# A change to a kernel

A Trainium2 kernel in raw Bass for eight cores. Each change is traced through the code before it is run; then its result is given, and at the end why.

## The inputs

From the reference program:

~~~python
kernel_name = 'mk_macaron_d1_jaxref_2048_daf3ff'
def setup_inputs(seed: int = 0):
    np.random.seed(seed)
    _w = jnp.asarray
    def _L0_attn_setup():
        import jax, jax.numpy as jnp
        import numpy as np
        HIDDEN = 2048
        NUM_HEADS = 16
        HEAD_DIM = 128
        BLOCK_SIZE = 64
        NUM_ACTIVE_BLOCKS = 4
        NEG_INF = -1e+30
        def _block_diagonal_additive_mask(seq_len: int) -> jnp.ndarray:
            bandwidth = NUM_ACTIVE_BLOCKS // 2
            bid = jnp.arange(seq_len) // BLOCK_SIZE
            active = jnp.abs(bid[:, None] - bid[None, :]) <= bandwidth
            return jnp.where(active, 0.0, NEG_INF).astype(jnp.float32)
        key = jax.random.key(seed)
        k0, k1, k2, k3, k4 = jax.random.split(key, 5)
        B, S = (2, 2048)
        scale = 1.0 / np.sqrt(HIDDEN)
        return {'hidden_states': jax.random.normal(k0, (B, S, HIDDEN), dtype=jnp.float32), 'Wq': jax.random.normal(k1, (HIDDEN, NUM_HEADS * HEAD_DIM), dtype=jnp.float32) * scale, 'Wk': jax.random.normal(k2, (HIDDEN, NUM_HEADS * HEAD_DIM), dtype=jnp.float32) * scale, 'Wv': jax.random.normal(k3, (HIDDEN, NUM_HEADS * HEAD_DIM), dtype=jnp.float32) * scale, 'Wo': jax.random.normal(k4, (NUM_HEADS * HEAD_DIM, HIDDEN), dtype=jnp.float32) * scale}
    _L0_attn_in = _L0_attn_setup()
    def _L0_ffn_setup():
        import jax, jax.numpy as jnp
        import numpy as np
        B, S, D, K, R = (4, 2048, 2048, 8, 64)
        key = jax.random.key(seed)
        ks = jax.random.split(key, 7)
        x = jax.random.normal(ks[0], (B, S, D), dtype=jnp.float32)
        U = jax.random.normal(ks[1], (K, D, R), dtype=jnp.float32) * 0.02
        V = jax.random.normal(ks[2], (K, R, D), dtype=jnp.float32) * 0.02
        W1 = jax.random.normal(ks[3], (D, D), dtype=jnp.float32) * 0.02
        b1 = jnp.zeros((D,), dtype=jnp.float32)
        W2 = jax.random.normal(ks[4], (D, K), dtype=jnp.float32) * 0.02
        b2 = jnp.zeros((K,), dtype=jnp.float32)
        return {'x': x, 'U': U, 'V': V, 'W1': W1, 'b1': b1, 'W2': W2, 'b2': b2}
    _L0_ffn_in = _L0_ffn_setup()
    _d = {
        "L0_attn_hidden_states": _L0_attn_in["hidden_states"],
        "L0_attn_Wq": _L0_attn_in["Wq"],
        "L0_attn_Wk": _L0_attn_in["Wk"],
        "L0_attn_Wv": _L0_attn_in["Wv"],
        "L0_attn_Wo": _L0_attn_in["Wo"],
        "L0_ffn_U": _L0_ffn_in["U"],
        "L0_ffn_V": _L0_ffn_in["V"],
        "L0_ffn_W1": _L0_ffn_in["W1"],
        "L0_ffn_b1": _L0_ffn_in["b1"],
        "L0_ffn_W2": _L0_ffn_in["W2"],
        "L0_ffn_b2": _L0_ffn_in["b2"],
    }
    _x0 = _d["L0_attn_hidden_states"]
    _d["L0_attn_hidden_states"] = jax.random.normal(jax.random.fold_in(jax.random.key(seed), 1), (4, 4096, 2048), dtype=_x0.dtype)
    del _x0
    return _d
~~~

## The kernel

This version passes the check below. Parts that the changes do not touch are left out, as marked.

~~~python
from collections import deque
from contextlib import ExitStack
import numpy as np
import ml_dtypes
import concourse.bass as bass
import concourse.mybir as mybir
from concourse.bass_utils import run_bass_kernel_spmd
F32 = mybir.dt.float32
BF16 = mybir.dt.bfloat16
AF = mybir.ActivationFunctionType
ALU = mybir.AluOpType
AX = mybir.AxisListType
BF = ml_dtypes.bfloat16
D = 2048
NT = 17
NQ = 16
NEG = -1.0e30
EPS = 1e-5
QSCALE = float(128 ** -0.5)
GROUPS = [(0, 3), (3, 2), (5, 3), (8, 3), (11, 3), (14, 3)]
QGROUPS = [(0, 3), (3, 2), (5, 3), (8, 3), (11, 3), (14, 2)]
NG = 6
GROUP_OF = {t: g for g, (a, n) in enumerate(GROUPS) for t in range(a, a + n)}
PAIRS = 8
# ... lines 25 to 28 left out
        self.h, self.name, self.n, self.at, self.known = h, name, 0, {}, known
    def mark(self, key, by=1):
        self.n += by
        self.at[key] = self.n
        return self.h, by
# ... lines 34 to 37 left out
class Waiter:
    def __init__(self, e):
        self.e, self.seen = e, {}
    def wait_ge(self, sig, key):
        v = sig.of(key)
        if self.seen.get(sig.name, 0) < v:
            self.seen[sig.name] = v
            self.e.wait_ge(sig.h, v)
    def own(self, sig):
        if self.seen.get(sig.name, 0) < sig.n:
            self.seen[sig.name] = sig.n
            self.e.wait_ge(sig.h, sig.n)
def tiles(L, g):
    a, n = (GROUPS if L == "a" else QGROUPS)[g]
    return range(a, a + n)
def schedule():
    steps = []
    go = steps.append
# ... lines 56 to 61 left out
    tb = {"n": 0, "first": {}}
    hs = {"a": 0, "c": 0}
# ... lines 64 to 70 stand in the diff
    soft_at = [None]
    def load_x(t, w1=None):
# ... lines 73 to 89 stand in the diff
        hs[L] += 1
        go(("w1", L, g, e, i, before))
        logits(L)
        go(("relu", L, g, e, i, s))
        lg_late[L] = (g, e, s)
    def logits(L):
        if lg_late[L] is not None:
            g, e, s = lg_late[L]
            lg_late[L] = None
            go(("logits", L, g, e, s, soft_at[0]))
# ... lines 100 to 103 left out
    def vu(L, g, filler):
        ts = list(tiles(L, g))
        n = len(ts)
        held = []
        def z(t, i):
            s = zs[L]
            zs[L] += 1
            go(("z", L, g, t, i, s))
            return s
        def zturn(t, s):
            k = zts[L]
            zts[L] += 1
            go(("zturn", L, g, t, s, tb["n"], k))
            tb["n"] += 1
            return k
        for t in range(n):
            i, before = r(("dve_z", (L, g, t)))
            go(("v", L, g, t, i, before))
            if t == 0 and (L, g) not in soft:
                logits(L)
                softmax(L, g)
            held.append(z(t, i) if t < 2 else i)
        zT = [zturn(0, held[0])]
        if n == 3:
            held[2] = z(2, held[2])
        filler()
        for t in range(1, n):
            zT.append(zturn(t, held[t]))
        for t in range(n):
            for cg in range(4):
                i, before = r(("dve_u", (L, ts[t], cg)))
                go(("u", L, g, ts[t], cg, zT[t], i, before))
# ... lines 136 to 246 stand in the diff
    bank["at"] %= 4
    tb["first"]["attention"] = tb["n"]
# ... lines 249 to 260 left out
    for pr in range(PAIRS):
        for g in range(NG):
            work = [("k", 0), ("k", 1), ("q", 0), ("q", 1)]
            work += [("v", k) for k in range(GROUPS[g][1])]
            for n, (kind, k) in enumerate(work):
# ... lines 266 to 277 stand in the diff
                    elif pr == PAIRS - 1:
                        go(("load_wo", 0))
# ... lines 280 to 294 left out
    def wo(t, cg):
        i, before = r(("dve_x2", (t, cg)))
# ... lines 297 to 302 left out
    for cg in range(4):
# ... lines 304 to 314 left out
        for cg in range(4):
# ... lines 316 to 333 left out
    for cg in range(4):
# ... lines 335 to 342 left out
    where = {4: 0, 5: 1, 0: 0, 1: 1, 2: 0, 3: 1}
    def load_x2(t):
# ... lines 345 to 377 stand in the diff
                softmax("c", 4)
# ... lines 379 to 401 stand in the diff
                f()
        if g + 1 < 4:
            vu("c", g, lambda: w1("c", g + 1, 0))
        else:
            vu("c", g, lambda: logits("c"))
    return steps, xslot, where, tb["first"], units[0]
def emit(known):
# ... lines 409 to 421 stand in the diff
    didb = nc.dram_tensor("d_idb", [128, 128], BF16, kind="ExternalInput")
# ... lines 423 to 429 stand in the diff
    def at(name, off, cols, dt):
        return nc.alloc_sbuf_tensor_at(name, [128, cols], dt, offset=base + off)
# ... lines 432 to 434 left out
    def S(name):
        if name not in sigs:
            sigs[name] = Signal(ctx.enter_context(nc.semaphore(name)), name, known)
        return sigs[name]
    def view(t, off, *dims):
        return bass.AP(t, off, [[t.ap().ap[0][0], 128], *[list(d) for d in dims]])
# ... lines 441 to 450 stand in the diff
    xoff = [0, 12288, 20480, 32768, 45056, 57344]
    xn2T = [at(f"xn2T{g}", xoff[g], 16 * 128 * GROUPS[g][1], BF16) for g in range(NG)]
# ... lines 453 to 456 left out
    wS = {(n, s): at(f"w{n}S{s}", slab[s] + 8192 * j, 4096, BF16)
# ... lines 458 to 463 left out
    Wo = [at(f"Wo{s}", woff[s], 8192, BF16) for s in range(4)]
# ... lines 465 to 467 left out
    W1c = [at(f"W1c{s}", o, 8192, BF16) for s, o in enumerate((73728, 122880, 0, 16384))]
    Vc = at("Vc", 147456, 8192, BF16)
    Uc = at("Uc", 32768, 8192, BF16)
# ... lines 471 to 485 left out
    lnb = [tiny(f"lnb{s}", 24 * 3, F32) for s in range(2)]
    mvb = [tiny(f"mvb{s}", 6, F32) for s in range(2)]
    sdb = [tiny(f"sdb{s}", 9, F32) for s in range(2)]
# ... lines 489 to 499 left out
    V = {"a": Va, "c": Vc}
    U = {"a": Ua, "c": Uc}
    xnT = {"a": xnTa, "c": xnTc}
    xnb = {"a": xna, "c": xnc}
    hT = {"a": hTa, "c": hTc}
    zt = {"a": zta, "c": ztc}
    zTb = {"a": zTa, "c": zTc}
    def xbuf(L, t):
# ... lines 508 to 523 stand in the diff
    last_unit = {}
    unit_of = {}
    for st in steps:
# ... lines 527 to 529 left out
    last_v = {"a": {}, "c": {}}
    for st in steps:
        if st[0] == "v":
            last_v[st[1]][st[2]] = (st[1], st[2], st[3])
    soft_order = {L: [st[2] for st in steps if st[0] == "softmax" and st[1] == L] for L in "ac"}
    def o_stores(t):
# ... lines 536 to 541 stand in the diff
        sp = Waiter(e)
        for st in steps:
            kind = st[0]
            if kind == "load_x":
                _, t, s, before, w1 = st
                if before is not None:
                    sp.wait_ge(S("dve_xn"), ("ln2", before))
                    if before < NQ:
                        sp.wait_ge(S(f"x1_stored{s}"), before)
                if w1 is not None:
                    sp.wait_ge(S("w1_loaded_a" + ("lo0" if w1 == 0 else "lo1")), w1)
                e.dma_start(Xa[s][:, :], dx[t * 128:(t + 1) * 128, :]).then_inc(
                    *S(f"x_loaded{s}").mark(t, 16))
            elif kind == "store" and st[1] == "a":
                t = st[2]
                if t < NQ:
                    sp.wait_ge(S("dve_u"), ("a", t, 3))
                    s = xslot[("a", t)]
# ... lines 560 to 579 stand in the diff
                if u >= NP:
                    sp.wait_ge(S("pe_o"), u - NP)
# ... lines 582 to 584 left out
            elif kind == "store_o":
                _, u, pr, t = st
                sp.wait_ge(S("dve_o"), u)
                e.dma_start(od[t * 128:(t + 1) * 128, pr * 256:(pr + 1) * 256],
                            ost[u % 4][:, :]).then_inc(*S(f"o_stored{u % 4}").mark(u, 16))
            elif kind == "load_x2" or kind == "load_x1" and st[1] >= 5:
                _, t, s, before = st
                if before[0] == "proj":
                    sp.wait_ge(S("pe_proj"), before[1:])
# ... lines 594 to 628 left out
            elif kind == "store":
                t = st[2]
                s = xslot[("c", t)]
                sp.wait_ge(S("dve_u"), ("c", t, 3))
                e.dma_start(dy[t * 128:(t + 1) * 128, :], Xc[s][:, :]).then_inc(
                    *S(f"y_stored{s}").mark(t, 16))
        for t in range(NQ):
            sp.wait_ge(S(f"y_stored{xslot[('c', t)]}"), t)
    def gpsimd(e):
        gp = Waiter(e)
        for st in steps:
            kind = st[0]
# ... lines 641 to 678 stand in the diff
                gp.wait_ge(S(f"x1_stored{xslot[('a', t)]}"), t)
                e.dma_start(Xc[s][:, :], x1d[t * 128:(t + 1) * 128, :]).then_inc(
                    *S(f"x1_early{t}").mark(t, 16))
            elif kind == "load_wo":
# ... lines 683 to 689 stand in the diff
                if s == 0:
                    gp.wait_ge(S("pe_o"), n_units - 1)
                    for name, u in o_stores(NQ - 1):
# ... lines 693 to 705 stand in the diff
        def turn_bank(n):
            if n == tb_first["last"] or n == tb_first["last"] + 1:
                pe.wait_ge(S("act_p"), (n_units - 1, 1))
            elif n >= 2:
                pe.wait_ge(S("act_turned"), ("n", n - 2))
            pe.wait_ge(S("const_idb"), 0)
# ... lines 712 to 721 stand in the diff
                                         (n % 2) * 1024 + (j + 1) * 128],
                                      b[:, c * 128:(c + 1) * 128], idb[:, :])
                ins.then_inc(*S("pe_turned").mark(n))
                S("pe_turned").at[("xn", L, xn, half)] = S("pe_turned").n
            elif kind == "w1":
                _, L, g, e1, i, before = st
                w = len(tiles(L, g)) * 128
                if L == "a" and e1 < 4 and e1 % 4 >= 2:
                    pe.wait_ge(S("w1_loaded_ahi0"), 0)
                else:
# ... lines 732 to 738 stand in the diff
                                   W1[L][e1 // 4][:, c * 512 + (e1 % 4) * 128:
                                                  c * 512 + (e1 % 4 + 1) * 128],
                                   src[:, c * w:(c + 1) * w], start=(c == 0), stop=(c == 15))
                ins.then_inc(*S("pe_w1").mark((L, g, e1)))
            elif kind == "logits":
                _, L, g, e1, s, softmax_before = st
# ... lines 745 to 779 left out
            elif kind == "u":
                _, L, g, t, cg, k, i, before = st
                pe.wait_ge(S(f"u_loaded_{L}"), 0)
                pe.wait_ge(S("act_turned"), ("z", L, k))
# ... lines 784 to 788 left out
                ins.then_inc(*S("pe_u").mark((L, t, cg)))
                S("pe_u").at[("zT", L, k)] = S("pe_u").n
            elif kind == "proj":
                _, pk, pr, g, k, i, before = st
                s = pr % 2
                a, n = GROUPS[g] if pk != "q" else QGROUPS[g]
# ... lines 795 to 801 stand in the diff
                    if pk == "v":
# ... lines 803 to 811 left out
                ins.then_inc(*S("pe_proj").mark((pk, pr, g, k)))
                S("pe_proj").at[(pr, g)] = S("pe_proj").n
            elif kind == "scores":
                _, u, pr, t = st
# ... lines 816 to 851 left out
            elif kind == "wo":
                _, t, cg, i, before = st
# ... lines 854 to 856 left out
                pe.wait_ge(S(f"wo_loaded{cg}"), cg)
# ... lines 858 to 864 left out
                ins.then_inc(*S("pe_wo").mark((t, cg)))
    def vector(e):
        dve = Waiter(e)
# ... lines 868 to 904 stand in the diff
                n = len(tiles(L, g))
# ... lines 906 to 908 left out
                ch = S("dve_soft")
# ... lines 910 to 915 left out
                e.tensor_add(three(lgb), three(pL, col), view(B2b, 0, (0, n), (1, 8))).then_inc(
                    *S("dve_logits").mark((L, g)))
                dve.own(S("dve_logits"))
                e.tensor_reduce(m, three(lgb), AX.X, ALU.max).then_inc(*ch.mark("at"))
# ... lines 920 to 923 left out
                e.tensor_reduce(s, three(exb), AX.X, ALU.add).then_inc(*ch.mark("at"))
                dve.own(ch)
                e.reciprocal(r, s).then_inc(*ch.mark("at"))
                dve.own(ch)
                e.scalar_tensor_tensor(three(al), three(exb), 0.5, wide(8), ALU.mult,
                                       ALU.mult).then_inc(*ch.mark((L, g)))
            elif kind == "z":
                _, L, g, t, i, s = st
                dve.wait_ge(S("pe_v"), (L, g, t))
# ... lines 933 to 940 stand in the diff
                    *S("dve_z").mark((L, g, t)))
            elif kind == "u":
                _, L, g, t, cg, k, i, before = st
                dve.wait_ge(S("pe_u"), (L, t, cg))
# ... lines 945 to 951 stand in the diff
                    lo = h * 512 + (320 if half == 0 else 0)
                    e.memset(pS[64 * half:64 * half + 64, lo:lo + 64], NEG).then_inc(
# ... lines 954 to 956 left out
            elif kind == "proj" and st[1] == "q":
                _, pk, pr, g, k, i, before = st
                a, n = QGROUPS[g]
# ... lines 960 to 965 stand in the diff
                _, u, pr, t = st
# ... lines 967 to 969 left out
                e.reduce_max(a[:, 0:2], view(pS, c0, (512, 2), (1, w)), AX.X, negate=True).then_inc(
                    *S("dve_max").mark(u))
            elif kind == "values":
                _, u, pr, t = st
                a = att[u % 8]
                dve.wait_ge(S("act_p"), (u, 1))
                e.reciprocal(a[:, 4:6], a[:, 2:4]).then_inc(*S("dve_rs").mark(u))
# ... lines 977 to 983 left out
            elif kind == "wo":
                _, t, cg, i, before = st
                s = x2_slot[t]
                xs = Xc[s][:, cg * 512:(cg + 1) * 512]
                if t < 5:
                    dve.wait_ge(S(f"x1_early{t}"), t)
                else:
                    dve.wait_ge(S(f"xc_loaded{s}"), ("load_x1", t))
                dve.wait_ge(S("pe_wo"), (t, cg))
                e.tensor_add(xs, xs, R[i][:, :]).then_inc(*S("dve_x2").mark((t, cg)))
    def scalar(e):
        act = Waiter(e)
        for name, dst, src in (("b1", b1T, db1), ("b2", B2b, db2), ("idb", idb, didb)):
            e.dma_start(dst[:, :], src[:, :]).then_inc(*S("const_" + name).mark(0, 16))
# ... lines 998 to 1022 stand in the diff
            elif kind == "relu":
                _, L, g, e1, i, s = st
                w = len(tiles(L, g)) * 128
                act.wait_ge(S("pe_w1"), (L, g, e1))
# ... lines 1027 to 1031 left out
            elif kind == "softmax":
                _, L, g = st
# ... lines 1034 to 1037 left out
            elif kind == "zturn":
                _, L, g, t, s, n, k = st
                act.wait_ge(S("pe_turned"), n)
                if k >= 3:
                    act.wait_ge(S("pe_u"), ("zT", L, k - 3))
                e.copy(zTb[L][k % 3][:, :], pT[:, (n % 2) * 1024: (n % 2) * 1024 + 512]).then_inc(
                    *S("act_turned").mark(("n", n)))
                S("act_turned").at[("z", L, k)] = S("act_turned").n
            elif kind == "proj" and st[1] != "q":
                _, pk, pr, g, k, i, before = st
                a, n = GROUPS[g]
                w = n * 128
# ... lines 1050 to 1059 stand in the diff
                else:
                    t = a + k
                    e.copy(Vb[pr % 2][:, t * 256:(t + 1) * 256], R[i][:, 0:256]).then_inc(
                        *S("act_kv").mark((pk, pr, g, k)))
            elif kind == "scores":
                _, u, pr, t = st
# ... lines 1066 to 1077 left out
    x2_again = set()
    for st in steps:
# ... lines 1080 to 1084 left out
    for st in steps:
# ... lines 1086 to 1097 left out
    return emit(known)[0]
def _host_inputs(L0_attn_hidden_states, L0_attn_Wq, L0_attn_Wk, L0_attn_Wv,
# ... lines 1100 to 1114 stand in the diff
    b1t = np.ascontiguousarray(np.asarray(L0_ffn_b1, np.float32).reshape(16, 128).T)
    b2b = np.ascontiguousarray(
# ... lines 1117 to 1121 left out
    for core in range(8):
        b, half = core // 2, core % 2
# ... lines 1124 to 1137 left out
        b, half = core // 2, core % 2
# ... lines 1139 to 1141 left out
~~~

## The check

Each version is built for the chip and then run in the instruction-level simulator with its race detector on. The run must end, and the outputs must be finite and agree with the reference within bounds. A version can fail by a data race, a semaphore race, a deadlock, NaN or inf, wrong values, a read of memory that it has not written, or a refusal by the build. The simulator fills memory that was never written with NaN and refuses most reads of bytes that still belong to an earlier tile.

## Change 1, to the kernel above

~~~diff
--- before.py
+++ after.py
@@ -64,7 +64,7 @@
     zs = {"a": 0, "c": 0}
     zts = {"a": 0, "c": 0}
     xn = {"a": 0, "c": 0}
-    xs = deque((s, None) for s in range(7))
+    xs = deque((s, None) for s in range(8))
     xslot = {}
     lg_late = {"a": None, "c": None}
     soft = set()
@@ -73,17 +73,39 @@
         s, before = xs.popleft()
         xslot[("a", t)] = s
         go(("load_x", t, s, before, w1))
-    def ln_stats(k, L, ts, use):
-        go(("ln_stats", k, L, tuple(ts), use))
-    def ln_apply(k, L, i, t, use):
+    norms = [0]
+    held_norm = {}
+    def ln_stats(L, t, use):
+        k = norms[0] % 2
+        norms[0] += 1
+        held_norm[(use, t)] = k
+        go(("ln_stats", k, L, t, use))
+    def ln_apply(L, t, use):
         n = xn[L]
         xn[L] = n + 1
-        go(("ln_apply", k, L, i, t, use, n))
+        go(("ln_apply", held_norm[(use, t)], L, t, use, n))
+        if use == "ln2":
+            go(("store_xn2", t, n))
+            xs.append((xslot[("a", t)], t))
         return n
-    def ln_turn(L, n, dst, g, w, i, t, use):
+    def pe_turn(L, g, t, n, use):
+        ts = list(tiles(L, g))
         for half in range(2):
-            go(("ln_turn", L, n, half, dst, g, w, i, t, use, tb["n"]))
+            go(("ln_turn", L, n, half, g, len(ts), ts.index(t), t, use, tb["n"]))
             tb["n"] += 1
+    def dma_turn(L, g, t, n, use):
+        ts = list(tiles(L, g))
+        go(("dma_turn", L, n, g, len(ts), ts.index(t), t, use))
+    def norm_steps(L, ts, use, then=lambda t, n: None):
+        ts = list(ts)
+        out = [lambda: ln_stats(L, ts[0], use)]
+        for i, t in enumerate(ts):
+            def step(i=i, t=t):
+                if i + 1 < len(ts):
+                    ln_stats(L, ts[i + 1], use)
+                then(t, ln_apply(L, t, use))
+            out.append(step)
+        return out
     def w1(L, g, e):
         i, before = r(("act_h", (L, g, e)))
         s = hs[L]
@@ -136,111 +158,69 @@
             go(("store", L, ts[t]))
             if L == "c":
                 xc_free.append((xslot[("c", ts[t])], "y", ts[t]))
-    def ln2_do(g, i):
-        t = GROUPS[g][0] + i
-        n = ln_apply(1, "a", i, t, "ln2")
-        xs.append((xslot[("a", t)], t))
-        return n
-    def ln2_part(g):
-        n = GROUPS[g][1]
-        kept = {}
-        def begin():
-            ln_stats(1, "a", tiles("a", g), "ln2")
-            for i in range(min(2, n)):
-                kept[i] = ln2_do(g, i)
-        def one(i):
-            def run():
-                ln_turn("a", kept[i], "xn2s", g, n, i, GROUPS[g][0] + i, "ln2")
-                if i == n - 1:
-                    go(("store_xn2", g))
-                if i == 0 and n == 3:
-                    kept[2] = ln2_do(g, 2)
-            return run
-        return begin, [one(i) for i in range(n)]
-    def ln1_part(g):
-        n = GROUPS[g][1]
-        a = GROUPS[g][0]
-        kept = {}
-        def begin():
-            ln_stats(0, "a", tiles("a", g), "ln1")
-            for i in range(min(2, n)):
-                kept[i] = ln_apply(0, "a", i, a + i, "ln1")
-        def one(i):
-            def run():
-                ln_turn("a", kept[i], "xnT", g, n, i, a + i, "ln1")
-                if i == 0 and n == 3:
-                    kept[2] = ln_apply(0, "a", 2, a + 2, "ln1")
-            return run
-        return begin, [one(i) for i in range(n)]
     for t in range(3):
         load_x(t)
     go(("weights_a",))
-    for t in range(3, 7):
+    for t in range(3, 8):
         load_x(t, 0 if t < 5 else 1)
-    for i, t in enumerate(tiles("a", 0)):
-        ln_stats(i % 2, "a", [t], "ln1")
-        n = ln_apply(i % 2, "a", 0, t, "ln1")
-        ln_turn("a", n, "xnT", 0, 3, i, t, "ln1")
-    b1, t1 = ln1_part(1)
+    for t in tiles("a", 0):
+        ln_stats("a", t, "ln1")
+        pe_turn("a", 0, t, ln_apply("a", t, "ln1"), "ln1")
+    first = norm_steps("a", tiles("a", 1), "ln1", lambda t, n: turn1.append((t, n)))
+    turn1 = []
+    third = norm_steps("a", tiles("a", 2), "ln1", lambda t, n: dma_turn("a", 2, t, n, "ln1"))
     for s in range(4):
         for e in range(4 * s, 4 * s + 4):
             w1("a", 0, e)
-            if e == 0:
-                b1()
-            if e in (2, 3):
-                t1[e - 2]()
+            if s == 0 and e < 3:
+                first[e]()
+            if s == 0 and e >= 2:
+                t, n = turn1[e - 2]
+                pe_turn("a", 1, t, n, "ln1")
         for e in range(4 * s, 4 * s + 4):
             w1("a", 1, e)
             if e == 12:
                 softmax("a", 0)
-    vu("a", 0, lambda: None)
-    logits("a")
+            if s == 2:
+                third[e - 8]()
+    vu("a", 0, lambda: logits("a"))
     softmax("a", 1)
-    begin, turns = ln2_part(0)
-    begin()
-    for f in turns:
-        f()
-    load_x(7)
-    begin1, turns1 = ln1_part(2)
-    begin1()
     vu("a", 1, lambda: None)
-    for f in turns1:
-        f()
     w1("a", 2, 0)
     for g in range(2, NG):
         hooks = {}
-        b2, t2 = ln2_part(g - 1)
-        hooks[0] = [b2]
-        for i, f in enumerate(t2):
-            hooks.setdefault(5 + i, []).append(f)
+        def hook(e, f):
+            hooks.setdefault(e, []).append(f)
+        before = list(range(0, 5)) if g == 2 else list(tiles("a", g - 1))
+        for i, f in enumerate(norm_steps("a", before, "ln2")):
+            hook(i + 1, f)
         if g + 1 < NG:
-            b1, t1 = ln1_part(g + 1)
             def more_x(g=g):
                 for t in tiles("a", g + 1):
                     if ("a", t) not in xslot:
                         load_x(t)
-            hooks.setdefault(7, []).append(more_x)
-            hooks.setdefault(8, []).append(b1)
-            for i, f in enumerate(t1):
-                hooks.setdefault(12 + i, []).append(f)
+            hook(len(before) + 1, more_x)
+            for i, f in enumerate(norm_steps("a", tiles("a", g + 1), "ln1",
+                                             lambda t, n, g=g: dma_turn("a", g + 1, t, n, "ln1"))):
+                hook(11 + i, f)
         else:
-            hooks.setdefault(8, []).append(lambda: go(("slabs", 0)))
+            hook(8, lambda: go(("slabs", 0)))
             for e, gs in ((4, (0,)), (8, (1, 2)), (12, (3,))):
-                hooks.setdefault(e, []).append(
-                    lambda gs=gs, e=e: [go(("load_xn2T", q, e - 1)) for q in gs])
-        for f in hooks.pop(0, []):
-            f()
+                hook(e, lambda gs=gs, e=e: [go(("load_xn2T", t, e - 1))
+                                            for q in gs for t in tiles("a", q)])
         for e in range(1, 16):
             w1("a", g, e)
             for f in hooks.pop(e, []):
                 f()
+        assert not hooks
         if g + 1 < NG:
             vu("a", g, lambda: w1("a", g + 1, 0))
         else:
-            go(("load_xn2T", 4, 15))
+            for t in tiles("a", 4):
+                go(("load_xn2T", t, 15))
             vu("a", g, lambda: logits("a"))
-    begin, turns = ln2_part(NG - 1)
-    begin()
+    tail = norm_steps("a", tiles("a", NG - 1), "ln2")
+    tail[0]()
     events = {}
     slot = [0]
     bank["of"] = 4
@@ -266,12 +246,14 @@
                 i, before = r(("dve_q" if kind == "q" else "act_kv", (kind, pr, g, k)))
                 go(("proj", kind, pr, g, k, i, before))
                 if pr == 0 and g == 0:
-                    if n >= 4:
-                        turns[n - 4]()
+                    if n == 0:
+                        go(("mask",))
+                    if n in (0, 1, 2):
+                        tail[n + 1]()
                     if n == 6:
-                        go(("mask",))
                         go(("slabs", 1))
-                        go(("load_xn2T", 5, None))
+                        for t in tiles("a", NG - 1):
+                            go(("load_xn2T", t, None))
                 if n == 0 and g == 0:
                     if 0 < pr < PAIRS - 1:
                         go(("slabs", pr + 1))
@@ -345,33 +327,16 @@
         s, *before = xc_free.popleft()
         xslot[("c", t)] = s
         go(("load_x2", t, s, tuple(before)))
-    def ln3_part(g):
-        n = QGROUPS[g][1]
-        a = QGROUPS[g][0]
-        kept = {}
-        def begin():
-            ln_stats(0, "c", tiles("c", g), "ln3")
-            for i in range(min(2, n)):
-                kept[i] = ln_apply(0, "c", i, a + i, "ln3")
-        def one(i):
-            def run():
-                ln_turn("c", kept[i], "xnT", g, n, i, a + i, "ln3")
-                if i == 0 and n == 3:
-                    kept[2] = ln_apply(0, "c", 2, a + 2, "ln3")
-            return run
-        return begin, [one(i) for i in range(n)]
-    begin, turns = ln3_part(4)
-    begin()
-    for f in turns:
+    def ln3(g, turn):
+        return norm_steps("c", tiles("c", g), "ln3", lambda t, n: turn("c", g, t, n, "ln3"))
+    for f in ln3(4, pe_turn):
         f()
+    ln35, ln30 = ln3(5, dma_turn), ln3(0, dma_turn)
     for s in range(4):
         for e in range(4 * s, 4 * s + 4):
             w1("c", 4, e)
-            if e == 0:
-                b5, t5 = ln3_part(5)
-                b5()
-            if e in (2, 3):
-                t5[e - 2]()
+            if e < 3:
+                ln35[e]()
         for e in range(4 * s, 4 * s + 4):
             w1("c", 5, e)
             if e == 12:
@@ -379,23 +344,20 @@
             if e == 3:
                 for t in tiles("c", 0):
                     load_x2(t)
-            if e == 8:
-                b0, t0 = ln3_part(0)
-                b0()
+            if 8 <= e < 12:
+                ln30[e - 8]()
     vu("c", 4, lambda: None)
     logits("c")
     softmax("c", 5)
-    vu("c", 5, lambda: [f() for f in t0])
+    vu("c", 5, lambda: None)
     w1("c", 0, 0)
     for g in range(0, 4):
         hooks = {}
         if g + 1 < 4:
             for t in tiles("c", g + 1):
                 load_x2(t)
-            b1, t1 = ln3_part(g + 1)
-            hooks[5] = [b1]
-            for i, f in enumerate(t1):
-                hooks[10 + 2 * i] = [f]
+            for i, f in enumerate(ln3(g + 1, dma_turn)):
+                hooks[5 + i] = [f]
         for e in range(1, 16):
             w1("c", g, e)
             for f in hooks.pop(e, []):
@@ -409,13 +371,13 @@
     nc = bass.Bass("TRN2", target_bir_lowering=False)
     steps, xslot, where, tb_first, n_units = schedule()
     dx = nc.dram_tensor("x", [NT * 128, D], F32, kind="ExternalInput")
-    dw1 = nc.dram_tensor("w1", [D, D], F32, kind="ExternalInput")
-    dwq = nc.dram_tensor("wq", [D, D], F32, kind="ExternalInput")
-    dwk = nc.dram_tensor("wk", [D, D], F32, kind="ExternalInput")
-    dwv = nc.dram_tensor("wv", [D, D], F32, kind="ExternalInput")
-    dwo = nc.dram_tensor("wo", [D, D], F32, kind="ExternalInput")
-    dvf = nc.dram_tensor("vflat", [D, 512], F32, kind="ExternalInput")
-    duf = nc.dram_tensor("uflat", [512, D], F32, kind="ExternalInput")
+    dw1 = nc.dram_tensor("w1", [512, 8192], F32, kind="ExternalInput")
+    dwq = nc.dram_tensor("wq", [1024, 4096], F32, kind="ExternalInput")
+    dwk = nc.dram_tensor("wk", [1024, 4096], F32, kind="ExternalInput")
+    dwv = nc.dram_tensor("wv", [1024, 4096], F32, kind="ExternalInput")
+    dwo = nc.dram_tensor("wo", [512, 8192], F32, kind="ExternalInput")
+    dvf = nc.dram_tensor("vflat", [128, 8192], F32, kind="ExternalInput")
+    duf = nc.dram_tensor("uflat", [128, 8192], F32, kind="ExternalInput")
     dw2 = nc.dram_tensor("w2p", [128, 128], F32, kind="ExternalInput")
     db1 = nc.dram_tensor("b1t", [128, 16], F32, kind="ExternalInput")
     db2 = nc.dram_tensor("b2b", [128, 8], F32, kind="ExternalInput")
@@ -423,7 +385,7 @@
     dy = nc.dram_tensor("y", [NQ * 128, D], F32, kind="ExternalOutput")
     x1d = nc.dram_tensor("x1d", [NQ * 128, D], F32, kind="Internal")
     x2d = nc.dram_tensor("x2d", [NQ * 128, D], F32, kind="Internal")
-    xn2d = nc.dram_tensor("xn2d", [128, 16 * NT * 128], BF16, kind="Internal")
+    xn2d = nc.dram_tensor("xn2d", [NT * 128, D], BF16, kind="Internal")
     od = nc.dram_tensor("od", [NQ * 128, D], BF16, kind="Internal")
     ctx = ExitStack()
     base = (nc.sbuf_base + 31) // 32 * 32
@@ -441,10 +403,10 @@
     W1a = [at(f"W1a{s}", 16384 * s, 8192, BF16) for s in range(4)]
     Va = at("Va", 65536, 8192, BF16)
     Ua = at("Ua", 81920, 8192, BF16)
-    Xa = [at(f"Xa{s}", 98304 + 8192 * s, D, F32) for s in range(7)]
+    xaoff = [98304, 147456, 114688, 122880, 131072, 139264, 106496, 180224]
+    Xa = [at(f"Xa{s}", o, D, F32) for s, o in enumerate(xaoff)]
     xnTa = [at(f"xnTa{s}", 155648 + 12288 * s, 16 * 384, BF16) for s in range(2)]
-    xn2s = at("xn2s", 180224, 16 * 384, BF16)
-    xna = [at(f"xna{s}", 192512 + 4096 * s, D, BF16) for s in range(2)]
+    xna = [at(f"xna{s}", 188416 + 4096 * s, D, BF16) for s in range(3)]
     hTa = [at(f"hTa{s}", 200704 + 768 * s, 384, BF16) for s in range(3)]
     zta = [at(f"zta{s}", 203008 + 1024 * s, 512, BF16) for s in range(2)]
     zTa = [at(f"zTa{s}", 205056 + 1024 * s, 512, BF16) for s in range(3)]
@@ -508,16 +470,8 @@
         return X[L][xslot[(L, t)]]
     def xnt(L, g):
         return xnT[L][g % 2] if L == "a" else xnT[L][where[g]]
-    def w_cols(dram, col0, width):
-        n = dram.shape[1]
-        return bass.AP(dram, col0, [[n, 128], [128 * n, 16], [1, width]])
-    def w_rows(dram, row0):
-        return bass.AP(dram, row0 * D, [[D, 128], [128 * D, 4], [1, D]])
-    def xn2_rows(g):
-        a, n = GROUPS[g]
-        return bass.AP(xn2d, a * 128, [[16 * NT * 128, 128], [NT * 128, 16], [1, n * 128]])
-    def wcol(t, off, width):
-        return view(t, off, (512, 16), (1, width))
+    def block(dram, i):
+        return dram[i * 128:(i + 1) * 128, :]
     def unit(t):
         j0 = 1 if t == 0 else 0
         return j0, j0 * 128, 384 - j0 * 128
@@ -536,6 +490,22 @@
         u = unit_of[(PAIRS - 1, t)]
         return [(f"o_stored{v % 4}", v) for v in range(u - 3, u + 1)]
     before_c = {0: 4, 1: 5, 2: 0, 3: 1}
+    xn_size = {"a": 3, "c": 2}
+    xn_goes = {}
+    for st in steps:
+        if st[0] == "ln_turn":
+            xn_goes[(st[1], st[2])] = ("pe_turned", ("xn", st[1], st[2], 1))
+        elif st[0] == "dma_turn":
+            xn_goes[(st[1], st[2])] = (f"xn_turned_{st[1]}{st[2] % xn_size[st[1]]}", st[2])
+        elif st[0] == "store_xn2":
+            xn_goes[("a", st[2])] = (f"xn2_stored{st[2] % 3}", st[2])
+    turned = {}
+    for st in steps:
+        if st[0] == "ln_turn":
+            turned[(st[8], st[7])] = ("act_turned", (st[8], st[7], 1))
+        elif st[0] == "dma_turn":
+            turned[(st[7], st[6])] = xn_goes[(st[1], st[2])]
+    xn2_of = {st[1]: st[2] for st in steps if st[0] == "store_xn2"}
     def w1_key(e):
         return ("lo" if e % 4 < 2 else "hi", e // 4)
     def sync(e):
@@ -560,20 +530,36 @@
                     e.dma_start(x1d[t * 128:(t + 1) * 128, :], Xa[s][:, :]).then_inc(
                         *S(f"x1_stored{s}").mark(t, 16))
             elif kind == "store_xn2":
-                g = st[1]
+                _, t, n = st
+                sp.wait_ge(S("dve_xn"), ("ln2", t))
+                e.dma_start(xn2d[t * 128:(t + 1) * 128, :], xna[n % 3][:, :]).then_inc(
+                    *S(f"xn2_stored{n % 3}").mark(n, 16))
+            elif kind == "dma_turn":
+                _, L, n, g, w, i, t, use = st
+                sp.wait_ge(S("dve_xn"), (use, t))
+                if L == "a":
+                    sp.wait_ge(S("pe_v"), last_v["a"][g - 2])
+                elif g in before_c:
+                    sp.wait_ge(S("pe_v"), last_v["c"][before_c[g]])
+                else:
+                    sp.wait_ge(S("pe_proj"), (PAIRS - 1, 5))
+                z = xn_size[L]
+                e.dma_start_transpose(view(xnt(L, g), i * 128, (128 * w, 16), (1, 128)),
+                                      xnb[L][n % z][:, :]).then_inc(
+                    *S(f"xn_turned_{L}{n % z}").mark(n, 16))
+            elif kind == "load_xn2T":
+                _, t, after = st
+                g = GROUP_OF[t]
                 a, n = GROUPS[g]
-                sp.wait_ge(S("act_turned"), ("ln2", a + n - 1, 1))
-                e.dma_start(bass.AP(xn2d, a * 128, [[16 * NT * 128, 128], [NT * 128, 16],
-                                                    [1, n * 128]]),
-                            view(xn2s, 0, (n * 128, 16), (1, n * 128))).then_inc(
-                    *S(f"xn2_stored{g}").mark(g, 16))
-            elif kind == "load_xn2T" and st[2] is not None:
-                _, g, after = st
-                a, n = GROUPS[g]
-                sp.wait_ge(S("pe_w1"), ("a", NG - 1, after))
-                sp.wait_ge(S(f"xn2_stored{g}"), g)
-                e.dma_start(view(xn2T[g], 0, (n * 128, 16), (1, n * 128)),
-                            xn2_rows(g)).then_inc(*S(f"xn2T_loaded{g}").mark(g, 16))
+                if after is None:
+                    sp.wait_ge(S("pe_v"), last_v["a"][NG - 1])
+                    sp.wait_ge(S("pe_w1"), ("a", NG - 1, 15))
+                else:
+                    sp.wait_ge(S("pe_w1"), ("a", NG - 1, after))
+                sp.wait_ge(S(f"xn2_stored{xn2_of[t] % 3}"), xn2_of[t])
+                e.dma_start_transpose(view(xn2T[g], (t - a) * 128, (n * 128, 16), (1, 128)),
+                                      xn2d[t * 128:(t + 1) * 128, :]).then_inc(
+                    *S(f"xn2T_loaded{t}").mark(t, 16))
             elif kind == "scores":
                 _, u, pr, t = st
                 sp.wait_ge(S("act_p"), (u, 1))
@@ -641,38 +627,29 @@
             if kind == "weights_a":
                 for h, name in enumerate(("lo", "hi")):
                     e.dma_start(view(W1a[0], h * 256, (512, 16), (1, 256)),
-                                w_cols(dw1, h * 256, 256)).then_inc(
+                                bass.AP(dw1, h * 256, [[8192, 128], [512, 16], [1, 256]])).then_inc(
                         *S(f"w1_loaded_a{name}0").mark(0, 16))
                 e.dma_start(W2b[:, :], dw2[:, :]).then_inc(*S("w2_loaded").mark(0, 16))
                 for s in range(1, 4):
-                    e.dma_start(wcol(W1a[s], 0, 512), w_cols(dw1, s * 512, 512)).then_inc(
+                    e.dma_start(W1a[s][:, :], block(dw1, s)).then_inc(
                         *S(f"w1_loaded_alo{s}").mark(s, 16))
-                e.dma_start(wcol(Va, 0, 512), w_cols(dvf, 0, 512)).then_inc(
+                e.dma_start(Va[:, :], dvf[:, :]).then_inc(
                     *S("v_loaded_a").mark(0, 16))
-                e.dma_start(view(Ua, 0, (D, 4), (1, D)), w_rows(duf, 0)).then_inc(
+                e.dma_start(Ua[:, :], duf[:, :]).then_inc(
                     *S("u_loaded_a").mark(0, 16))
             elif kind == "slabs":
                 pr = st[1]
                 s = pr % 2
                 if pr < 2:
-                    for t in ((10, 11, 12) if pr == 0 else (14, 15, 16)):
+                    for t in ((11, 12, 13) if pr == 0 else (10, 14, 16)):
                         if t < NQ:
                             gp.wait_ge(S(f"x1_stored{xslot[('a', t)]}"), t)
                         gp.wait_ge(S("dve_xn"), ("ln2", t))
                 else:
                     gp.wait_ge(S("pe_proj"), (pr - 2, NG - 1))
                 for n, src in (("k", dwk), ("q", dwq), ("v", dwv)):
-                    e.dma_start(view(wS[(n, s)], 0, (256, 16), (1, 256)),
-                                w_cols(src, pr * 256, 256)).then_inc(
+                    e.dma_start(wS[(n, s)][:, :], block(src, pr)).then_inc(
                         *S(f"slab_{n}{s}").mark(pr, 16))
-            elif kind == "load_xn2T" and st[2] is None:
-                g = st[1]
-                n = GROUPS[g][1]
-                gp.wait_ge(S("pe_v"), last_v["a"][NG - 1])
-                gp.wait_ge(S("pe_w1"), ("a", NG - 1, 15))
-                gp.wait_ge(S(f"xn2_stored{g}"), g)
-                e.dma_start(view(xn2T[g], 0, (n * 128, 16), (1, n * 128)),
-                            xn2_rows(g)).then_inc(*S(f"xn2T_loaded{g}").mark(g, 16))
             elif kind == "load_x1" and st[1] < 5:
                 _, t, s, before = st
                 gp.wait_ge(S("pe_proj"), before[1:])
@@ -683,7 +660,7 @@
                 cg = st[1]
                 gp.wait_ge(S("pe_proj"), (PAIRS - 2, 5) if cg == 0 else
                            (PAIRS - 1, {1: 1, 2: 2, 3: 4}[cg]))
-                e.dma_start(wcol(Wo[cg], 0, 512), w_cols(dwo, cg * 512, 512)).then_inc(
+                e.dma_start(Wo[cg][:, :], block(dwo, cg)).then_inc(
                     *S(f"wo_loaded{cg}").mark(cg, 16))
             elif kind == "load_w1c":
                 s = st[1]
@@ -693,13 +670,13 @@
                         gp.wait_ge(S(name), u)
                 else:
                     gp.wait_ge(S("pe_wo"), (NQ - 1, s - 1))
-                e.dma_start(wcol(W1c[s], 0, 512), w_cols(dw1, s * 512, 512)).then_inc(
+                e.dma_start(W1c[s][:, :], block(dw1, s)).then_inc(
                     *S(f"w1_loaded_clo{s}").mark(s, 16))
             elif kind == "weights_c":
                 gp.wait_ge(S("pe_wo"), (NQ - 1, 3))
-                e.dma_start(wcol(Vc, 0, 512), w_cols(dvf, 0, 512)).then_inc(
+                e.dma_start(Vc[:, :], dvf[:, :]).then_inc(
                     *S("v_loaded_c").mark(0, 16))
-                e.dma_start(view(Uc, 0, (D, 4), (1, D)), w_rows(duf, 0)).then_inc(
+                e.dma_start(Uc[:, :], duf[:, :]).then_inc(
                     *S("u_loaded_c").mark(0, 16))
     def tensor(e):
         pe = Waiter(e)
@@ -712,10 +689,10 @@
         for st in steps:
             kind = st[0]
             if kind == "ln_turn":
-                _, L, xn, half, dst, g, w, i, t, use, n = st
+                _, L, xn, half, g, w, i, t, use, n = st
                 turn_bank(n)
                 pe.wait_ge(S("dve_xn"), (use, t))
-                b = xnb[L][xn % 2]
+                b = xnb[L][xn % xn_size[L]]
                 for j in range(8):
                     c = half * 8 + j
                     ins = e.transpose(pT[:, (n % 2) * 1024 + j * 128:
@@ -732,7 +709,9 @@
                     pe.wait_ge(S(f"w1_loaded_{L}lo{e1 // 4}"), e1 // 4)
                 if before is not None:
                     pe.wait_ge(S(before[0]), before[1])
-                pe.wait_ge(S("act_turned"), ("ln1" if L == "a" else "ln3", tiles(L, g)[-1], 1))
+                for t in tiles(L, g):
+                    name, key = turned[("ln1" if L == "a" else "ln3", t)]
+                    pe.wait_ge(S(name), key)
                 src = xnt(L, g)
                 for c in range(16):
                     ins = e.matmul(R[i][:, 0:w],
@@ -795,7 +774,8 @@
                 sw = GROUPS[g][1] * 128
                 w = n * 128
                 pe.wait_ge(S(f"slab_{pk}{s}"), pr)
-                pe.wait_ge(S(f"xn2T_loaded{g}"), g)
+                for t in ((a + k,) if pk == "v" else range(a, a + n)):
+                    pe.wait_ge(S(f"xn2T_loaded{t}"), t)
                 pe.wait_ge(S(before[0]), before[1])
                 ws = wS[(pk, s)]
                 for c in range(16):
@@ -868,37 +848,35 @@
         for st in steps:
             kind = st[0]
             if kind == "ln_stats":
-                _, k, L, ts, use = st
-                n = len(ts)
+                _, k, L, t, use = st
                 ch = S("dve_ln")
-                lns, mv, sd = lnb[k], mvb[k], sdb[k]
-                for i, t in enumerate(ts):
-                    if use == "ln1":
-                        dve.wait_ge(S(f"x_loaded{xslot[(L, t)]}"), t)
-                    elif use == "ln3" and ("load_x2", t) in x2_again:
-                        dve.wait_ge(S(f"xc_loaded{xslot[(L, t)]}"), ("load_x2", t))
-                    elif use == "ln3":
-                        dve.wait_ge(S("dve_x2"), (t, 3))
-                    else:
-                        dve.wait_ge(S("dve_u"), ("a", t, 3))
-                    for j in range(4):
-                        e.bn_stats(lns[:, i * 24 + j * 6: i * 24 + j * 6 + 6],
-                                   xbuf(L, t)[:, j * 512:(j + 1) * 512]).then_inc(*ch.mark("at"))
-                    dve.own(ch)
-                    e.bn_aggr(mv[:, 2 * i:2 * i + 2], lns[:, i * 24:(i + 1) * 24]).then_inc(
-                        *ch.mark("at"))
+                if use == "ln1":
+                    dve.wait_ge(S(f"x_loaded{xslot[(L, t)]}"), t)
+                elif use == "ln3" and ("load_x2", t) in x2_again:
+                    dve.wait_ge(S(f"xc_loaded{xslot[(L, t)]}"), ("load_x2", t))
+                elif use == "ln3":
+                    dve.wait_ge(S("dve_x2"), (t, 3))
+                else:
+                    dve.wait_ge(S("dve_u"), ("a", t, 3))
+                for j in range(4):
+                    e.bn_stats(lnb[k][:, j * 6: j * 6 + 6],
+                               xbuf(L, t)[:, j * 512:(j + 1) * 512]).then_inc(*ch.mark("at"))
                 dve.own(ch)
-                e.tensor_scalar_add(sd[:, 0:n], view(mv, 1, (2, n)), EPS).then_inc(
-                    *S("dve_var").mark((use, ts[0])))
-                dve.wait_ge(S("act_root"), (use, ts[0]))
-                e.reciprocal(sd[:, 6:6 + n], sd[:, 3:3 + n]).then_inc(*ch.mark((use, ts[0])))
+                e.bn_aggr(mvb[k][:, 0:2], lnb[k][:, 0:24]).then_inc(*ch.mark("at"))
+                dve.own(ch)
+                e.tensor_scalar_add(sdb[k][:, 0:1], mvb[k][:, 1:2], EPS).then_inc(
+                    *S("dve_var").mark((use, t)))
             elif kind == "ln_apply":
-                _, k, L, i, t, use, xn = st
+                _, k, L, t, use, xn = st
+                dve.wait_ge(S("act_root"), (use, t))
+                e.reciprocal(sdb[k][:, 2:3], sdb[k][:, 1:2]).then_inc(*S("dve_ln").mark((use, t)))
                 dve.own(S("dve_ln"))
-                if xn >= 2:
-                    dve.wait_ge(S("pe_turned"), ("xn", L, xn - 2, 1))
-                e.tensor_scalar(xnb[L][xn % 2][:, :], xbuf(L, t)[:, :], mvb[k][:, 2 * i:2 * i + 1],
-                                sdb[k][:, 6 + i:7 + i], ALU.subtract, ALU.mult).then_inc(
+                z = xn_size[L]
+                if xn >= z:
+                    name, key = xn_goes[(L, xn - z)]
+                    dve.wait_ge(S(name), key)
+                e.tensor_scalar(xnb[L][xn % z][:, :], xbuf(L, t)[:, :], mvb[k][:, 0:1],
+                                sdb[k][:, 2:3], ALU.subtract, ALU.mult).then_inc(
                     *S("dve_xn").mark((use, t)))
             elif kind == "softmax":
                 _, L, g = st
@@ -933,8 +911,6 @@
                 dve.wait_ge(S("dve_soft"), (L, g))
                 if s >= 2:
                     dve.wait_ge(S("pe_turned"), ("z", L, s - 2))
-                elif L == "c":
-                    dve.wait_ge(S("pe_turned"), ("xn", "c", 1, 1))
                 e.tensor_mul(view(zt[L][s % 2], 0, (64, 8), (1, 64)),
                              view(R[i], 0, (64, 8), (1, 64)),
                              view(alb[g % 2], t * 8, (1, 8), (0, 64))).then_inc(
@@ -945,7 +921,7 @@
                 xs = xbuf(L, t)[:, cg * 512:(cg + 1) * 512]
                 e.tensor_add(xs, xs, R[i][:, :]).then_inc(*S("dve_u").mark((L, t, cg)))
             elif kind == "mask":
-                n = tb_first["attention"] + 5
+                n = tb_first["attention"] - 1
                 dve.wait_ge(S("act_turned"), ("n", n))
                 for q in range(4):
                     h, half = q // 2, q % 2
@@ -960,6 +936,9 @@
                 o = k * NQ * 128 + a * 128
                 w = n * 128
                 dve.wait_ge(S("pe_proj"), (pk, pr, g, k))
+                if pr == 1:
+                    for t in (14, 15, 16):
+                        dve.wait_ge(S(f"xn2_stored{xn2_of[t] % 3}"), xn2_of[t])
                 e.tensor_scalar_mul(Qb[pr % 2][:, o:o + w], R[i][:, 0:w], QSCALE).then_inc(
                     *S("dve_q").mark((pk, pr, g, k)))
             elif kind == "scores":
@@ -998,25 +977,14 @@
         for st in steps:
             kind = st[0]
             if kind == "ln_stats":
-                _, k, L, ts, use = st
-                n = len(ts)
-                act.wait_ge(S("dve_var"), (use, ts[0]))
-                e.activation(sdb[k][:, 3:3 + n], sdb[k][:, 0:n], AF.Sqrt).then_inc(
-                    *S("act_root").mark((use, ts[0])))
+                _, k, L, t, use = st
+                act.wait_ge(S("dve_var"), (use, t))
+                e.activation(sdb[k][:, 1:2], sdb[k][:, 0:1], AF.Sqrt).then_inc(
+                    *S("act_root").mark((use, t)))
             elif kind == "ln_turn":
-                _, L, xn, half, dst, g, w, i, t, use, n = st
+                _, L, xn, half, g, w, i, t, use, n = st
                 act.wait_ge(S("pe_turned"), n)
-                if dst == "xnT":
-                    out = xnt(L, g)
-                    if L == "a" and g >= 2:
-                        act.wait_ge(S("pe_v"), last_v["a"][g - 2])
-                    if L == "c" and g in before_c:
-                        act.wait_ge(S("pe_v"), last_v["c"][before_c[g]])
-                else:
-                    out = xn2s
-                    if g:
-                        act.wait_ge(S(f"xn2_stored{g - 1}"), g - 1)
-                e.copy(view(out, half * 8 * 128 * w + i * 128, (128 * w, 8), (1, 128)),
+                e.copy(view(xnt(L, g), half * 8 * 128 * w + i * 128, (128 * w, 8), (1, 128)),
                        view(pT, (n % 2) * 1024, (128, 8), (1, 128))).then_inc(
                     *S("act_turned").mark(("n", n)))
                 S("act_turned").at[(use, t, half)] = S("act_turned").n
@@ -1050,10 +1018,13 @@
                 act.wait_ge(S("pe_proj"), (pk, pr, g, k))
                 if pk == "k":
                     if pr == 0:
-                        act.wait_ge(S(f"x1_stored{xslot[('a', 13)]}"), 13)
-                        act.wait_ge(S("dve_xn"), ("ln2", 13))
-                    else:
-                        act.wait_ge(S("xn2_stored5"), 5)
+                        act.wait_ge(S(f"x1_stored{xslot[('a', 9)]}"), 9)
+                        act.wait_ge(S("dve_xn"), ("ln2", 9))
+                    elif pr == 1:
+                        act.wait_ge(S(f"x1_stored{xslot[('a', 15)]}"), 15)
+                        act.wait_ge(S("dve_xn"), ("ln2", 15))
+                        for t in (14, 15, 16):
+                            act.wait_ge(S(f"xn2_stored{xn2_of[t] % 3}"), xn2_of[t])
                     o = k * NT * 128 + a * 128
                     e.copy(Kb[pr % 2][:, o:o + w], R[i][:, 0:w]).then_inc(
                         *S("act_kv").mark((pk, pr, g, k)))
@@ -1100,15 +1071,17 @@
                  L0_attn_Wo, L0_ffn_U, L0_ffn_V, L0_ffn_W1, L0_ffn_b1,
                  L0_ffn_W2, L0_ffn_b2):
     x = np.asarray(L0_attn_hidden_states, dtype=np.float32)
-    w1 = np.ascontiguousarray(np.asarray(L0_ffn_W1, dtype=np.float32))
-    wq = np.ascontiguousarray(np.asarray(L0_attn_Wq, dtype=np.float32))
-    wk = np.ascontiguousarray(np.asarray(L0_attn_Wk, dtype=np.float32))
-    wv = np.ascontiguousarray(np.asarray(L0_attn_Wv, dtype=np.float32))
-    wo = np.ascontiguousarray(np.asarray(L0_attn_Wo, dtype=np.float32))
+    def runs(w, n):
+        w = np.asarray(w, dtype=np.float32).reshape(16, 128, n, D // n)
+        return np.ascontiguousarray(w.transpose(2, 1, 0, 3).reshape(n * 128, 16 * (D // n)))
+    w1, wo = runs(L0_ffn_W1, 4), runs(L0_attn_Wo, 4)
+    wq, wk, wv = runs(L0_attn_Wq, 8), runs(L0_attn_Wk, 8), runs(L0_attn_Wv, 8)
     U = np.asarray(L0_ffn_U, dtype=np.float32)
     V = np.asarray(L0_ffn_V, dtype=np.float32)
-    vflat = np.ascontiguousarray(V.transpose(2, 0, 1).reshape(D, 512))
-    uflat = np.ascontiguousarray(U.transpose(0, 2, 1).reshape(512, D))
+    vflat = np.ascontiguousarray(
+        V.transpose(2, 0, 1).reshape(16, 128, 512).transpose(1, 0, 2).reshape(128, 8192))
+    uflat = np.ascontiguousarray(
+        U.transpose(0, 2, 1).reshape(4, 128, D).transpose(1, 0, 2).reshape(128, 4 * D))
     W2 = np.asarray(L0_ffn_W2, dtype=np.float32)
     w2p = np.ascontiguousarray(
         W2.reshape(16, 128, 8).transpose(1, 0, 2).reshape(128, 128))
~~~

### Trace

**Step 1. Hunks in order.**
- `xs` goes from 7 to 8 entries, giving an eighth Xa slot.
- Norm helpers are rewritten: one tile per `ln_stats`/`ln_apply`, `norms % 2` picks lnb/mvb/sdb, and `norm_steps` runs statistics one tile ahead. `pe_turn` keeps PE transposes; `dma_turn` is new.
- Part a is rescheduled: group 0 and 1 by PE, groups 2 to 5 by DMA, ln2 in hooks; mask and tail move.
- Part c is rescheduled: group 4 by PE, 5 and 0 to 3 by DMA.
- DRAM weights become block layouts; xn2d becomes token-major.
- SBUF: `xaoff`, three `xna`, xn2s gone.
- `xn_size`, `xn_goes`, `turned`, `xn2_of` are new.
- SP gets `store_xn2`, `dma_turn`, `load_xn2T` per tile; GpSimd loads become plain blocks and its slab waits change.
- PE, DVE and ACT waits follow; host packs weights with `runs`.

**Step 2. SBUF map.** Do the moved buffers overlap? Xa occupies 98304 to 155648 in seven 8192-byte slots (147456 is slot 1, 106496 slot 6) plus 180224 to 188416. xnTa is 155648 to 180224. xna is 188416 + 3·4096 = 200704, where hTa begins. Nothing overlaps among these buffers.

**Step 3. Xa slots.** Tiles 0 to 7 take slots 0 to 7. In group 2, `before` is tiles 0 to 4; norm steps land on hooks 1 to 6, and `more_x` follows on hook 6, so `xs` holds 0 to 4. Tiles 8, 9, 10 get slots 0, 1, 2; 11, 12, 13 get 3, 4, 5; 14, 15, 16 get 6, 7, 0. `sp.wait_ge(S("dve_xn"), ("ln2", before))` and the x1_stored wait order each reuse. The last ln1 hook is 14, so `assert not hooks` holds.

**Step 4. Statistics slots.** Does one-ahead reuse clobber sdb? The order is stats t0 (k=0), stats t1 (k=1), apply t0, stats t2 (k=0). Apply precedes the reuse. ACT's write to `sdb[k][:, 1:2]` follows `dve_var`, which follows `dve.own(ch)` and so the earlier reciprocal. The reciprocal is followed by `dve.own(S("dve_ln"))`, a wait on a semaphore, which the Trainium skill's VectorE page names as one way to keep the next instruction from reading a stale per-partition scalar.

**Step 5. Transposing streams.** The Trainium skill's DMA page says transposes in flight from two streams corrupt each other silently. Both `dma_turn` and every `load_xn2T` are issued in `sync`, and the GpSimd branch is removed, so there is one stream. The operands are BF16 with SBUF destinations and 128 partitions.

**Step 6. xn2T regions.** Group 0 (0 to 12288) is loaded after w1 e=3, and groups 1 and 2 (up to 32768) after 7. Group 3 (up to 45056) waits for 11 and group 4 (up to 57344) for 15. Group 5 crosses into Va at 65536 and waits for `last_v["a"][NG - 1]`. Each load also waits on its own tile's `xn2_stored`. These close on the printed waits.

**Step 7. xna ring in part a.** Numbers n: group 0 is 0, 1, 2 and group 1 is 3, 4, both by PE; group 2 is 5, 6, 7 by DMA, placed at e=8 to 11 of group 1. With z=3, `xn_goes` for n=5, 6, 7 names n=2, 3, 4, all PE turns already in program order. SP's transpose of n=5 waits for `last_v["a"][0]`, reached in `vu("a", 0)` later. DVE does not wait for n=5 until n=8, the first ln2, which is issued after `vu("a", 1)`. No cycle forms here.

**Step 8. xnc ring in part c.** Is the same placement safe with `"c": 2`? QGROUPS[4] is (11, 3), so n=0, 1, 2. QGROUPS[5] is (14, 2), so n=3, 4. Group 0 is (0, 3), so n=5, 6, 7. `ln30` has four steps, run by `if 8 <= e < 12: ln30[e - 8]()`:
- e=8: stats of tile 0.
- e=9: stats of tile 1, apply n=5, `dma_turn` n=5.
- e=10: stats of tile 2, apply n=6, `dma_turn` n=6.
- e=11: apply n=7, `dma_turn` n=7.

Apply n=5 waits for n=3 and n=6 for n=4. These are group 5 turns, which wait for `pe_proj` (7, 5), long past. Apply n=7 runs `name, key = xn_goes[(L, xn - z)]`, which is (`xn_turned_c1`, 5): the DMA transpose of n=5 must have completed.

That transpose is held on SP by `sp.wait_ge(S("pe_v"), last_v["c"][before_c[g]])`. With g=0, `before_c[0]` is 4, so the key is ("c", 4, 2), the last v matmul of `vu("c", 4)`. That call stands after the whole loop over s.

**Step 9. Can PE reach that v while DVE is stopped?** VectorE is strict FIFO, so everything DVE has after apply n=7 is stopped too. At e=12 the schedule emits w1 ("c", 5, 12), then `softmax("c", 4)`. The DVE part of that softmax (`tensor_add` into lgb, `tensor_reduce` max, the later sum) comes behind the blocked apply.

ACT has its own `elif kind == "softmax"` branch in the same step order. Its waits stand in lines left out. DVE's visible code computes lgb and its maximum before the branch and sums `exb` after it, and no visible DVE line writes an exponential, a function the skill assigns to ScalarE. ACT's softmax therefore depends on DVE's values and stops. It stands before relu e=13, 14, 15 of group 5 on ACT's in-order queue.

PE can issue w1 for e=13, and perhaps 14, but `logits` for e=13 consumes hT written by relu e=13. PE stops there, and `vu("c", 4)` is never reached.

**Step 10. The cycle closed.** DVE apply n=7 waits for SP's transpose n=5. SP waits for pe_v ("c", 4, 2). PE waits for relu e=13 on ACT. ACT waits for softmax c 4 from DVE. DVE is stopped at apply n=7. No timing changes this. The old code avoided it: `begin` applied only `min(2, n)` tiles, and the third apply came with the turns in the filler of `vu("c", 5)`, after `vu("c", 4)`.

**Step 11. Later c groups.** For g=0 to 2 the hooks start at e=5, and `dma_turn` for g+1 = 1, 2, 3 waits for v of group 5, 0, 1, all issued earlier. Only group 0's early placement is caught.

**Step 12. Remaining places.** The mask waits for turn `tb_first["attention"] - 1`, the last PE turn of part a, since the tail no longer uses pT. Host packing: `runs` gives row block n, partition p, column c·width + j, the layout of the former 16-run pattern in SBUF; `bass.AP(dw1, h * 256, [[8192, 128], [512, 16], [1, 256]])` reads block 0 correctly. The Trainium skill does not say whether `dma_start_transpose` accepts the three-dimensional destination, so a refusal stays a small possibility.

**Step 13. Weighing.** The cycle of steps 8 to 10 is certain on every schedule, resting on one hidden but strongly implied ACT wait. No earlier race or bad value was found on the printed lines. The forecast is a hang in part c, at the third ln3 apply of group 0.

Verdict before the run: it deadlocks (chance of passing: 7 in 100).

### Result

The version deadlocked.

~~~text
DeadlockException: Deadlock detected!
simulate(): machine quiescent with 5 timeline(s) still parked — deadlock:
  Core 0: DVE waits for SP, SP waits for PE, PE waits for DVE.
  Core 0: DVE is stuck at I-5157 (EventSemaphore, just before kernel.py:878): xn_turned_c1 (Sem183) is 16 and must be >= 32. SP I-1052 (DmaTransposeAnt, kernel.py:547) would add 16, but comes 1 instruction after I-1051, where SP is stuck; 5 more instructions would add to it.
  Core 0: SP is stuck at I-1051 (EventSemaphore, just before kernel.py:547): pe_v (Sem111) is 17 and must be >= 20. PE I-17576 (Matmult, kernel.py:746) would add 1, but comes 57 instructions after I-17519, where PE is stuck; 15 more instructions would add to it.
  Core 0: PE is stuck at I-17519 (EventSemaphore, just before kernel.py:732): dve_logits (Sem210) is 6 and must be >= 7. DVE I-5160 (TensorTensor, kernel.py:894) would add 1, but comes 3 instructions after I-5157, where DVE is stuck; 5 more instructions would add to it.
  Core 0: ACT is stuck at I-2666 (EventSemaphore, just before kernel.py:1004): dve_shift (Sem202) is 6 and must be >= 7. DVE I-5164 (TensorTensor, kernel.py:899) would add 1, but comes 7 instructions after I-5157, where DVE is stuck; 5 more instructions would add to it.
  Core 0: PL is stuck at I-19606 (EventSemaphore, just after kernel.py:679): barrier_Pool_Activation_PE_DVE_SP_gather (Sem96) is 0 and must be >= 4. ACT I-19597 (Drain, just after kernel.py:1011) would add 1, but comes 275 instructions after I-2666, where ACT is stuck; 3 more instructions would add to it.
~~~

## Trying a fix

Steps 8 to 10 found it: DVE's `xn_turned_c1` 32 is the transpose of n=5, SP's `pe_v` 20 is ("c", 4, 2), and PE's `dve_logits` 7 is group 4's softmax. The third apply must follow `vu("c", 4)`; the filler of `vu("c", 5)` supplies that.

~~~diff
--- before.py
+++ after.py
@@ -345,10 +345,10 @@
                 for t in tiles("c", 0):
                     load_x2(t)
-            if 8 <= e < 12:
+            if 8 <= e < 11:
                 ln30[e - 8]()
     vu("c", 4, lambda: None)
     logits("c")
     softmax("c", 5)
-    vu("c", 5, lambda: None)
+    vu("c", 5, ln30[3])
     w1("c", 0, 0)
     for g in range(0, 4):
~~~

Apply n=7 now follows group 4's softmax and v matmuls, so SP can finish n=5 first. No other norm takes its statistics slot meanwhile, and `w1("c", 0, 0)` still comes after `dma_turn` n=7. Groups 1 to 3 wait only for earlier v matmuls. The remaining risk is a race in part c that the hang hid, since the layout of xnTc and its neighbours is left out; a pass is likely. Chance of passing: 83 in 100.

The patched version passed the check.

The run confirms that all waits now resolve and that part c, up to the end, hides no second fault for the check; the patched version was not run on a chip. The patch cures the fault by placement and adds no wait. Tile 2's apply and transpose now stand after `vu("c", 4)`; the transpose of n=7 could not have run before that call's last v matmul anyway, since it has the same `pe_v` wait. The try's "must follow `vu("c", 4)`" is stricter than the report: the apply must follow the VectorE work that PE needs before those v matmuls, which in the report is group 4's softmax. A place between that softmax and `vu("c", 4)` was not run, and the bank waits of the v matmuls rest on left-out lines. The printed code shows no other place to mend.

## Why change 1 failed

An apply that waits for a DMA transpose must be emitted after whatever VectorE work that transpose's own wait needs. The rule comes from the code's waits and the skill pages: VectorE's queue is strict FIFO and matmuls keep program order. Before the change, `begin` applied only `min(2, n)` tiles, and the third came in the filler of `vu("c", 5)`. A chip would hang too (not run).

The trace in hindsight. Step 8 decided it and holds: apply n=7 waits for n=5, whose transpose waits for ("c", 4, 2).

Step 9 is false at "PE stops there", said of the logits of e=13 and their hT: PE stops on `dve_logits`, likely at the earlier logits of e=12, emitted with e=13's w1. Step 10 is false at "PE waits for relu e=13 on ACT": PE waits for DVE directly, so ACT is not a link. Both rested on left-out lines; ACT stopping in its softmax was right, by `dve_shift`. Step 13 is false where it rests the cycle on a hidden ACT wait: the reported cycle contains none. The try's "Steps 8 to 10 found it" holds for the fault, not for that link.

The doubt in step 12 is settled for the build and simulator only: the transposes with that destination were built and run, and the patched version passed.

To carry over. When a normalised-tile ring changes from PE transposes to DMA transposes, check for each apply which earlier transpose it waits for, what holds that transpose on its queue, and whether the apply's own engine still owes work before that event.
